# A change to a kernel

A Trainium2 kernel in raw Bass. Each change is traced through the code before it is run; then its result is given, and at the end why.

## The inputs

The reference program's inputs, by name, type and shape:

~~~text
L0_attn_x: float32 [1, 2048, 128]
L0_attn_Wq: float32 [128, 128]
L0_attn_bq: float32 [128]
L0_attn_Wk: float32 [128, 128]
L0_attn_bk: float32 [128]
L0_attn_Wv: float32 [128, 128]
L0_attn_bv: float32 [128]
L0_attn_Wo: float32 [128, 128]
L0_attn_bo: float32 [128]
L0_ffn_router_w: float32 [16, 128]
L0_ffn_gate_up_proj: float32 [16, 128, 256]
L0_ffn_down_proj: float32 [16, 128, 128]
L0_ffn_shared_gate_w: float32 [512, 128]
L0_ffn_shared_up_w: float32 [512, 128]
L0_ffn_shared_down_w: float32 [128, 512]
L0_c: float32 [1, 128]
L0_wmod: float32 [128, 768]
L1_attn_Wk: float32 [128, 16]
L1_attn_Wv: float32 [128, 16]
L1_attn_Wq: float32 [8, 128, 16]
L1_attn_Wp: float32 [128, 128]
L1_attn_bp: float32 [128]
L1_ffn_W_r: float32 [128, 128]
L1_ffn_W_k: float32 [128, 128]
L1_ffn_W_v: float32 [128, 128]
L1_ffn_mu_r: float32 [128]
L1_ffn_mu_k: float32 [128]
L1_c: float32 [1, 128]
L1_wmod: float32 [128, 768]
~~~

## The kernel

This version passes the check below. Parts that the changes do not touch are left out, as marked.

~~~python
import concourse.bass as bass
from concourse import mybir
from contextlib import ExitStack
F32 = mybir.dt.float32
BF16 = mybir.dt.bfloat16
F16 = mybir.dt.float16
U32 = mybir.dt.uint32
I32 = mybir.dt.int32
ALU = mybir.AluOpType
ACT = mybir.ActivationFunctionType
AX = mybir.AxisListType
S = 2048
CH = 512
EPS = 1e-5
NEG = -1e30
LEAD = {(L, u): 5 if L == 0 or u == 7 else 4 if u > 4 else 3 for L, n in ((0, 16), (1, 8)) for u in range(n)}
MOST = (3, 5)
LAG = 1
STORED = (16 * 7, 16 * 5)
LOADED = {"k": 64, "q": 64, "k1": 32, "q1": 32}
LEVEL = 4096.0
PARTS = {("k", c): 2 for c in range(4)} | {("q", 0): 2}
PICKED = (("k", 0), ("q", 0))
PART_OF = {"k": (0, 1, 0), "q": (0, 0, 1)}
GROUPS = ((0, 12, 0, 28), (12, 16, 28, 20))
NT = 48
SLOTS = (16, 8)
UNITS = ([(c, q) for c in range(4) for q in range(4)], [(c, q) for c in range(4) for q in range(2)])
DCOLS = (8, 16)
QUADS = (4, 2)
STEPS0 = 256
PO = {n: i + 1 for i, n in enumerate(("ones", "ex", "mh", "id0", "id", "h0", "va", "cst0", "cst", "idb", "mq0", "mq",
                                      "it0", "it1", "ub0", "xp0", "ub"))}
SCALED = {n: i + 1 for i, n in enumerate(("wo", "bo", "bp", "wp", "wvv", "dn"))}
def kts(L, u):
    return 16 if L == 0 else 4 * (UNITS[1][u][0] + 1)
def first_col(L, u, kt):
    return 0 if L == 0 else max(0, 128 * (kt - 4 * UNITS[1][u][0]))
def score_tiles(L, u):
    if L == 0:
        pairs = [(qt, kb) for kb in range(4) for qt in range(4)] if u == 0 else [(qt, kb) for qt in range(4) for kb in range(4)]
        return [(qt, pair, kb) for qt, kb in pairs for pair in (1, 0)]
    return [(qt, pair, kb) for qt in range(4) for kb in range(UNITS[1][u][0] + 1) for pair in range(2)]
class Plan:
    def __init__(self):
        self.order, self.turn, self.used, self.over, self.full, self.fills = [], {}, {}, {}, {}, {}
        self.slot, self.split_eng, self.xh_prev, self.pv = {}, {}, {}, {}
        self.wide, self.masks = set(), {}
        self.xb = self.pvs = self.s_next = self.t_next = self.tails = 0
        self.xh_key = [None, None]
        self.n_eng = {"dv": 0, "po": 0}
        self.gate = {}
    def stage(self, *a):
        self.order.append(a)
    def take(self, key, bank, over=(), filled=True):
        n = self.used.get(bank, 0)
        self.used[bank] = n + 1
        if filled:
            self.full[key] = self.fills[bank] = self.fills.get(bank, 0) + 1
        self.turn[key] = (bank, n)
        if over:
            self.over[key] = [(b, self.used.get(b, 0)) for b in over]
    def next_t(self):
        self.t_next += 1
        return f"T{(self.t_next - 1) % 3}"
    def norm(self, st, c):
        if st in (0, 3):
            self.xh_prev[st, c] = self.xh_key[c % 2]
        self.stage("norm", st, c)
    def turn_h(self, st, c, bank, over=()):
        self.take(("turn", st, c), bank, over)
        if st in (0, 3):
            self.xh_key[c % 2] = ("turn", st, c)
        self.stage("turn", st, c)
    def project(self, kind, c, bank, half=None):
        self.slot[kind, c] = len(self.slot)
        self.take((kind, c), bank)
        self.stage("project", kind, c, half)
    def split(self, kind, c, eng):
        self.n_eng[eng] += 1
        self.split_eng[kind, c] = (eng, self.n_eng[eng])
        self.stage("split", kind, c)
def make_plan():
    P = Plan()
    loads = []
    def load_slabs():
        while loads:
            kind, c = loads.pop(0)
            if (kind, c) not in PICKED:
                P.stage("load", kind, c, 0)
    def load_rest(*chunks):
        for kind, c in chunks:
            P.stage("load", kind, c, 1)
    def project(kind, c, bank):
        P.project(kind, c, bank)
    def split(kind, c, eng):
        P.split(kind, c, eng)
        loads.append((kind, c))
    later, after, light = {}, {}, {}
    ready = {}
    def at(step, *fns, book=later):
        for fn in fns:
            book.setdefault(step, []).append(fn)
    def at_side(step, *fns):
        at(step, *fns, book=light)
    def beside(key, *a):
        P.take((key,) + a, P.next_t())
        P.stage(key, *a)
    def keep_busy(n, bank="O", over=()):
        P.stage("keep_busy", n, bank, [(b, P.used.get(b, 0)) for b in (bank,) + over])
    def next_s():
        P.s_next += 1
        return f"S{(P.s_next - 1) % 2}"
    def between(key, *a):
        b = next_s()
        P.take((key,) + a, b, (b + "a", b + "b"))
        if key in ("up", "m1"):
            P.gate[(key,) + a] = len(P.gate) + 1
        P.stage(key, *a)
    def project_q(c, half):
        if half == 0:
            P.project("q", c, P.next_t(), half)
        else:
            P.stage("project", "q", c, half)
            P.split("q", c, "po")
            at_side(16 * c + 2, lambda: P.stage("load", "q", c, 0))
    def scaled_weights():
        beside("bias_v")
        P.stage("scale")
        for c in range(4):
            P.xb += 1
            P.stage("bias0", c)
    def route(s, c, wait=3):
        at_side(s, lambda: P.stage("stats", 1, c))
        at_side(s + 0.5, lambda: P.norm(1, c))
        at(s + wait, lambda: P.turn_h(1, c, P.next_t()))
        at(s + wait + 1, lambda: beside("logits", c))
        at_side(s + wait + 1.5, lambda: P.stage("top", c))
        at_side(s + wait + 2, lambda: P.stage("prep", c))
    def sort(s, g):
        t0, t1 = GROUPS[g][:2]
        at(s, lambda: beside("rank", g))
        for i, t in enumerate((1, 1.5, 2, 2.5, 3, 4)):
            at_side(s + t, lambda i=i: P.stage("place", g, i))
        for k, t in enumerate(range(t0, t1)):
            at_side(s + 3 + k / 2, lambda t=t: P.stage("scatter", g, t))
        for k in range(SLOTS[g]):
            at_side(s + 4.5 + k * (0.5 if g else 0.75), lambda k=k: P.stage("fetch", g, k, P.pvs))
        s += 4 + (t1 - t0) // 2
        at_side(s, lambda: P.stage("sorted", g))
        return s + 2
    def experts(s, g, pace):
        n = GROUPS[g][3] // 2
        def m0(p):
            if p < n:
                beside("m0", g, p)
        def m1(p):
            if 0 <= p < n:
                between("m1", g, p)
        def m2(p):
            if 0 <= p < n:
                beside("m2", g, p)
                for k in (2 * p + SLOTS[g], 2 * p + 1 + SLOTS[g]):
                    if k < GROUPS[g][3]:
                        P.stage("fetch", g, k, P.pvs)
        for p in range(n + 2):
            if g:
                at(s + int(pace * p), lambda p=p: (m0(p), m1(p - 1)), lambda p=p: m2(p - 2))
            else:
                at(s + int(pace * p), lambda p=p: (m0(p), m2(p - 2)), lambda p=p: m1(p - 1))
        return s + int(pace * (n + 1)) + 1
    def shared(s, c, apart):
        for bl in range(4):
            at(s + apart * bl, lambda bl=bl: between("up", c, bl))
        at(s + 4 * apart, lambda: between("down", c))
    def setup1(s, c):
        def accept():
            P.stage("accept", c)
            P.stage("stats", 2, c)
        def turn():
            P.turn_h(2, c, P.next_t())
            P.xb += 1
            P.stage("bias1", c)
        def rows():
            for kind in ("q1", "k1"):
                project(kind, c, P.next_t())
            for kind in ("q1", "k1"):
                split(kind, c, "dv")
            load_slabs()
            ready[c] = now[0] + (4 if c == 3 else 3)
        def values():
            beside("v1", c)
            P.stage("v1_copy", c)
        at_side(s, accept)
        at_side(s + 1, lambda: P.norm(2, c))
        late = int(c < 3)
        at(s + 2 + late, turn)
        at(s + 3 + late, rows)
        at(s + 4 + late, values)
    def mix(s, c):
        def turn():
            P.turn_h(3, c, P.next_t())
            at_side(now[0] + 1, lambda: P.stage("mix_x", c))
            at(now[0] + 2, lambda: beside("mix_k", c), lambda: beside("mix_r", c), book=after)
            at(now[0] + 4, lambda: beside("mix_v", c), book=after)
        at_side(s + 1, lambda: P.stage("stats", 3, c))
        at_side(s + 3, lambda: P.norm(3, c))
        at(s + 5, turn, book=after)
    def after_chunk(L, c, t):
        if L == 1:
            mix(t, c)
        elif c < 2:
            route(t + 5, c)
        elif c == 2:
            route(t + 2, 2)
            s = sort(t + 8, 0)
            shared(t + 7, 0, 3)
            s = experts(s, 0, 1)
            for i, wait in enumerate((0, 2, 5)):
                at_side(s + wait, lambda i=i: P.stage("gather", i))
            shared(s - 1, 1, 1)
            setup1(s + 3, 0)
            setup1(s + 5, 1)
            shared(s + 4, 2, 1)
            setup1(s + 9, 2)
        else:
            route(t + 1, 3, 2)
            shared(t + 5, 3, 1)
            s = sort(t + 5, 1)
            s = experts(s, 1, 0.6)
            at_side(s, lambda: P.stage("gather", 3))
            setup1(s + 3, 3)
    P.stage("silu")
    P.stage("stats", 0, 0)
    P.take(("mod", 0), "T2")
# ... lines 236 to 252 left out
    for kind, bank in (("k", "S0a"), ("q", "S0b")):
# ... lines 254 to 262 left out
    def values(c):
        P.take(("v", c), ("O", "T2")[c % 2])
        P.stage("values", c)
# ... lines 266 to 276 left out
    now = [-2]
# ... lines 278 to 282 left out
    def may_begin(L, u):
        return L == 0 or ready.get(UNITS[1][u][0], now[0] + 1) <= now[0]
    def may_score():
        if si[0] >= len(tiles):
            return False
        return may_begin(*tiles[si[0]][:2])
# ... lines 289 to 297 left out
            def neg_turn():
                P.take(("neg", L, u), P.next_t())
                P.stage("neg_turn", L, u)
                out[L, u] = 1
            urgent.append((now[0] + 2, neg_turn))
    def tail(d):
        first = {("o_turn", 0): "O", ("w_turn", 0): "T0", ("o_turn", 1): "O", ("y", 0): "T1", ("w_turn", 1): "T0", ("o_turn", 2): "O"}
# ... lines 305 to 326 left out
        def o_turn():
            (between if L == 1 and u < 6 else beside)("o_turn", L, u)
            if last:
                at(now[0] + (2 if u < 15 else 1), w_turn)
        def w_turn():
            beside("w_turn", L, c)
            at(now[0] + 1, y)
        def y():
            P.take(("y", L, c), P.next_t())
            P.stage("y", L, c, P.xb)
            after_chunk(L, c, now[0])
# ... lines 338 to 371 left out
    def do_light(half=0):
        for k in sorted(k for k in light if k <= now[0] + half):
            for fn in light.pop(k):
                fn()
    def do_later():
        if urgent and urgent[0][0] <= now[0]:
            urgent.pop(0)[1]()
            return
        for book in (later, after):
            k = min(book, default=now[0] + 1)
            if k <= now[0]:
                fn = book[k].pop(0)
                if not book[k]:
                    book.pop(k)
                fn()
                return
    def rate(L, J):
        k = 0
        for J2 in range(J, min(J + 24, len(steps))):
            due = sum(n for n, s0, of in zip(many, starts, units) if s0 - LEAD[of] <= J2 and may_begin(*of))
            k = max(k, -(-(due - si[0]) // (J2 - J + 1)))
        return min(k, MOST[L]) if may_score() else 0
# ... lines 394 to 408 left out
        elif i in (5, 7, 9, 11, 13, 15):
# ... lines 410 to 418 left out
        elif i in (25, 27, 29, 31):
# ... lines 420 to 437 left out
    now[0] = J = 0
    while J < len(steps) + LAG:
        L, u, _ = steps[min(J, len(steps) - 1)]
# ... lines 441 to 480 left out
    def __init__(self, engine, own):
        self.engine, self.own, self.n, self.met = engine, own, 0, {}
    def wait_ge(self, sem, value):
        if self.met.get(sem.name, 0) < value:
            self.engine.wait_ge(sem, value)
            self.met[sem.name] = value
    def tick(self, instruction):
        instruction.then_inc(self.own, 1)
        self.n += 1
    def settle(self):
        self.wait_ge(self.own, self.n)
def adaln_two_layers(nc, A, out):
    ctx = ExitStack()
    P = make_plan()
    order, turn = P.order, P.turn
    with ctx:
        def sb(name, shape, dt=F32):
            return ctx.enter_context(nc.sbuf_tensor(name, shape, dt))
        def pb(name, shape):
            return ctx.enter_context(nc.psum_tensor(name, shape, F32))
        def sem(name):
            return ctx.enter_context(nc.semaphore(name))
# ... lines 503 to 509 left out
        Vf = sb("Vf", [128, 8192])
        V1 = sb("V1", [128, 16, 17])
        xs = sb("xs", [128, 16, 128])
        hT = sb("hT", [128, 1 + S])
        xh = sb("xh", [128, 8, 128])
        PT = [sb(f"PT{i}", [128, 1024]) for i in range(4)]
# ... lines 516 to 547 left out
        XP = sb("XP", [128, 16, 128])
        OH = sb("OH", [128, 16, 16])
# ... lines 550 to 552 left out
        LT = sb("LT", [128, 16, 16])
# ... lines 554 to 558 left out
        sgT, suT = sb("sgT", [128, CH]), sb("suT", [128, CH])
        sdT = sb("sdT", [128, 4, 128])
# ... lines 561 to 581 left out
        Sb = {r: pb(r, [128, 2, CH]) for r in ("S0", "S1")}
        BANK = {r: pb(r, [128, CH])[:, :] for r in ("T0", "T1", "T2", "O")}
# ... lines 584 to 586 left out
        sorted_x = [nc.dram_tensor(f"sorted_x{g}", [GROUPS[g][3] * 128, 128], F32).ap() for g in range(2)]
        sorted_y = [nc.dram_tensor(f"sorted_y{g}", [GROUPS[g][3] * 128, 128], F32).ap() for g in range(2)]
        scratch = {n: nc.dram_tensor(f"rows_{n}", [3, 16 if n == "k1" else 128, S], F16).ap() for n in ("q", "k", "q1", "k1")}
# ... lines 590 to 594 left out
        gf = gB[:, :, :].rearrange("p g n -> p (g n)")
        XS = Vf[:, 0:3584].rearrange("p (i n) -> p i n", n=128)
        ams = [Vf[:, 3584 + CH * i:3584 + CH * i + CH] for i in range(4)]
        bsg, bt = Vf[:, 5632:5632 + CH], Vf[:, 6144:6144 + CH]
        pick = Vf[:, 0:256].bitcast(F16).rearrange("p (k s m) -> p k s m", k=2, s=2)
        hS, tS, acS = ([Vf[:, 6656 + 512 * k + 256 * i:6656 + 512 * k + 256 * i + 256] for i in range(2)] for k in range(3))
        Kf = Ks[:, :, :].rearrange("p a n -> p (a n)")
        mt = Wg[:, 0:10 * CH].rearrange("p (a n) -> p a n", n=CH)
        Wt = ([Wg[:, 384 * i:384 * i + 384] for i in range(SLOTS[0])],
# ... lines 604 to 606 left out
        F_SPLIT = {0: PT[0][:, 0:CH], 1: PT[0][:, CH:], 2: Os[:, 0, :]}
        def split_memory(kind, c):
            n = P.slot[kind, c]
            rows = 16 if kind == "k1" else 128
            if n < 3:
                return n, 0, F_SPLIT[n][0:rows], PT[1 + n][0:rows, 0:512].bitcast(F16).rearrange("p (s n) -> p s n", s=2)
            first = 3 if n % 2 else 4
            return 3 + n % 2, (n - first) // 2, qf[0:rows, n % 2, :], q3[0:rows, n % 2, :, :]
# ... lines 615 to 626 left out
        low_parts = {"dv": sem("low_parts_dv"), "po": sem("low_parts_po")}
# ... lines 628 to 633 left out
        pv_done, masked = sem("pv_done"), sem("masked")
        zero_x, one_hot, positions, expert_rows, score = (sem(n) for n in ("zero_x", "one_hot", "positions", "expert_rows", "score"))
        scattered = [sem("scattered0"), sem("scattered1")]
        gate_made, gate_tanh = sem("gate_made"), sem("gate_tanh")
        w_fetched = [[sem(f"w_fetched{g}_{i}") for i in range(SLOTS[g])] for g in range(2)]
        y_added, inverse, vw_made = (sem(n) for n in ("y_added", "inverse", "vw_made"))
        x_sorted = [[sem(f"x_sorted{g}_{i}") for i in range(GROUPS[g][3] // 4)] for g in range(2)]
# ... lines 641 to 647 left out
        def col(v):
            return v.rearrange("(n a) -> n a", a=1)
        def hc(c, a=0, b=CH):
            return hT[:, 1 + CH * c + a:1 + CH * c + b]
        def x_hat(s, t):
            return XP[:, t, :] if s in (1, 2) else xh[:, t % 8, :]
        def four(c):
            return slice(4 * c, 4 * c + 4)
        def global_unit(L, u):
            return u + 16 * L
        def step_no(L, j):
            return j + STEPS0 * L
        def shift_rows(L, u, h4):
            c, quad = UNITS[L][u]
            if L == 0:
                first = 32 * h4 + 24
                return Qs[first:first + 2, quad, CH * c:CH * c + CH]
            first = 64 * (h4 % 2) + 48
            return Q1[first:first + 2, 2 * quad + h4 // 2, CH * c:CH * c + CH]
        def tile(v, j):
            return v[:, 128 * j:128 * j + 128]
        def late_loads():
            return ((woT[:, :], A["L0_attn_Wo"]),
                    (boB[:, :], A["L0_attn_bo"].partition_broadcast(128)),
                    (bpB[:, :], A["L1_attn_bp"].partition_broadcast(128)),
                    (rwT[:, :], A["L0_ffn_router_w"]),
                    (sgT[:, :], A["L0_ffn_shared_gate_w"]), (suT[:, :], A["L0_ffn_shared_up_w"]),
                    (sdT[:, :, :], A["L0_ffn_shared_down_w"].rearrange("(b f) h -> f b h", f=128)),
                    (wk1[:, :], A["L1_attn_Wk"]), (wv1[:, :], A["L1_attn_Wv"]),
                    (wq1[:, :], A["L1_attn_Wq"].rearrange("c d q -> c (d q)")),
                    (wp1[:, :], A["L1_attn_Wp"]),
                    (wr[:, :], A["L1_ffn_W_r"]), (wkk[:, :], A["L1_ffn_W_k"]), (wvv[:, :], A["L1_ffn_W_v"]),
                    (mur[:, :], col(A["L1_ffn_mu_r"])), (muk[:, :], col(A["L1_ffn_mu_k"])))
        LD_W1 = 16 * 18
        def w_of(g, k):
            return Wt[g][k % SLOTS[g]]
        def two_before(g, p):
            return (g, p - 2) if p >= 2 else (0, GROUPS[0][3] // 2 - 2 + p) if g else None
        def two_tiles(v):
            return v.rearrange("p (k n) -> p k n", k=2)
        def pe_program(e):
            pe = Program(e, None)
            def opened(key):
                b, n = turn[key]
                pe.wait_ge(bank_free[b], n)
                for other, m in P.over.get(key, ()):
                    pe.wait_ge(bank_free[other], m)
                return BANK[b], bank_full[b]
            def done(key):
                b, n = turn[key]
                pe.wait_ge(bank_free[b], n + 1)
            def rows_in(c, quad, kb):
                for kind, chunk in (("k", kb), ("q", c)):
                    if chunk == 0 and quad == 0:
                        done(("pick", kind))
                    else:
                        pe.wait_ge(rows_loaded[kind, chunk, int(quad > 0 and (kind, chunk) in PARTS)], LOADED[kind])
            for name, *a in order:
# ... lines 706 to 825 left out
                elif name == "neg_turn":
                    L, u = a
                    U = global_unit(L, u)
# ... lines 829 to 835 left out
                elif name == "st":
# ... lines 837 to 844 left out
                    U = global_unit(L, u)
# ... lines 846 to 948 left out
                    for j in range(4):
                        m = e.matmul(bank[:, 16 * j:16 * j + 16], hc(c, 128 * j, 128 * j + 128), rwT[:, :], start=True, stop=True)
                    m.then_inc(full, 1)
                elif name == "up":
                    c, bl = a
                    done(("turn", 1, c))
                    pe.wait_ge(ld_w1, LD_W1)
                    _, full = opened(("up", c, bl))
                    two = Sb[turn["up", c, bl][0]]
                    e.matmul(two[:, 0, :], sgT[:, 128 * bl:128 * bl + 128], hc(c), start=True, stop=True).then_inc(gate_made, 1)
                    e.matmul(two[:, 1, :], suT[:, 128 * bl:128 * bl + 128], hc(c), start=True, stop=True).then_inc(full, 1)
                elif name == "down":
                    (c,) = a
                    bank, full = opened(("down", c))
                    pe.wait_ge(po_scaled, SCALED["dn"])
                    for bl in range(4):
                        done(("up", c, bl))
                        for j in range(4):
                            first = bl == 0 and j == 0
                            m = e.matmul(bank[:, 128 * j:128 * j + 128], ams[bl][:, 128 * j:128 * j + 128], sdT[:, bl, :], start=first, stop=True,
                                         skip_group_check=not first)
                    m.then_inc(full, 1)
                elif name == "rank":
                    (g,) = a
# ... lines 973 to 988 left out
                    for k in range(2):
                        m = e.transpose(bank[:, 128 * k:128 * k + 128], XS[:, 2 * p + k, :], idf[:, :])
                    m.then_inc(full, 1)
                elif name == "m1":
                    g, p = a
                    _, full = opened(("m1", g, p))
                    two = Sb[turn["m1", g, p][0]]
                    done(("m0", g, p))
                    for k in range(2):
                        i = 2 * p + k
                        pe.wait_ge(w_fetched[g][i % SLOTS[g]], 16 * (i // SLOTS[g] + 1))
                    for h in range(2):
                        for k in range(2):
                            m = e.matmul(two[:, h, 128 * k:128 * k + 128], w_of(g, 2 * p + k)[:, 128 * h:128 * h + 128],
                                         hS[p % 2][:, 128 * k:128 * k + 128], start=True, stop=True)
                        m.then_inc((gate_made, full)[h], 1)
                elif name == "m2":
                    g, p = a
                    bank, full = opened(("m2", g, p))
                    done(("m1", g, p))
                    for k in range(2):
                        m = e.matmul(bank[:, 128 * k:128 * k + 128], acS[p % 2][:, 128 * k:128 * k + 128], w_of(g, 2 * p + k)[:, 256:384],
                                     start=True, stop=True)
# ... lines 1012 to 1032 left out
        def dv_program(e):
            dv = Program(e, dv_own)
            def filled(key):
                b, n = turn[key]
                dv.wait_ge(bank_full[b], P.full[key])
                return BANK[b], bank_free[b]
            def done(key):
                b, n = turn[key]
                dv.wait_ge(bank_free[b], n + 1)
            def passed(key):
                b, n = turn[key]
                dv.wait_ge(bank_full[b], P.full[key])
# ... lines 1045 to 1050 left out
            for k, kind in enumerate(("k", "q")):
                for j, part in enumerate(PART_OF[kind]):
                    to = pick[:, k, part].rearrange("p (h two r) -> p h two r", h=2, two=2)[:, :, :, 8 * j:8 * j + 8]
                    e.tensor_copy(to, heads).then_inc(picks_made, 1)
            ups = []
            for name, *a in order:
                if name == "silu":
                    dv.wait_ge(ld_c, 32)
# ... lines 1059 to 1126 left out
                        e.tensor_tensor(parts[:, 1, :], f, parts[:, 0, :], ALU.subtract).then_inc(low_parts["dv"], 1)
# ... lines 1128 to 1183 left out
                elif name == "neg":
# ... lines 1185 to 1187 left out
                    U = global_unit(L, u)
# ... lines 1189 to 1231 left out
                    dv.tick(e.tensor_tensor(OH[:, ts, :], wv_, b4(wm[:, :].unsqueeze(2)), ALU.is_equal))
                    dv.settle()
                    e.tensor_copy(OHb[:, ts, :], OH[:, ts, :]).then_inc(one_hot, 1)
                elif name == "up":
                    c, bl = a
                    if ups:
                        done(("up",) + ups[-1])
                    ups.append((c, bl))
                    two = Sb[turn["up", c, bl][0]]
                    dv.wait_ge(gate_tanh, P.gate["up", c, bl])
                    dv.tick(e.scalar_tensor_tensor(bt, bsg, 1.0, two[:, 0, :], ALU.add, ALU.mult))
                    dv.settle()
                    if c > 0:
                        passed(("down", c - 1))
                    _, free = filled(("up", c, bl))
                    e.tensor_tensor(ams[bl], two[:, 1, :], bt, ALU.mult).then_inc(free, 1)
                elif name == "down":
                    (c,) = a
                    bank, free = filled(("down", c))
                    xv = xs[:, four(c), :]
                    e.tensor_tensor(xv, xv, bank.rearrange("p (t n) -> p t n", t=4), ALU.add).then_inc(free, 1)
                elif name == "place":
                    g, part = a
                    t0, t1, i0, ni = GROUPS[g]
# ... lines 1256 to 1292 left out
                        dv.tick(e.tensor_scalar(ef[:, 0:ni], ef[:, 0:ni], 15.0, 128.0, ALU.min, ALU.mult))
                        dv.settle()
                        e.tensor_copy(idxu[:, i0:i0 + ni], ef[:, 0:ni]).then_inc(expert_rows, 1)
                elif name == "m1":
                    g, p = a
                    two = Sb[turn["m1", g, p][0]]
                    tv = tS[p % 2]
                    dv.wait_ge(gate_tanh, P.gate["m1", g, p])
                    dv.tick(e.scalar_tensor_tensor(tv, tv, 1.0, two[:, 0, 0:256], ALU.add, ALU.mult))
                    dv.settle()
                    if two_before(g, p):
                        passed(("m2",) + two_before(g, p))
                    _, free = filled(("m1", g, p))
                    e.tensor_tensor(acS[p % 2], two[:, 1, 0:256], tv, ALU.mult).then_inc(free, 1)
                elif name == "accept":
                    (c,) = a
                    xv = xs[:, four(c), :]
                    dv.wait_ge(y_gathered[c], 64)
                    done(("down", c))
                    dv.tick(e.tensor_tensor(XP[:, four(c), :], XP[:, four(c), :], gB[:, 1, :].unsqueeze(1).to_broadcast([128, 4, 128]), ALU.mult))
                    dv.settle()
                    dv.tick(e.tensor_tensor(xv, xv, XP[:, four(c), :], ALU.add))
                elif name == "v1_copy":
                    (c,) = a
                    bank, free = filled(("v1", c))
                    dv.wait_ge(late_made, 1)
                    e.tensor_copy(V1[:, four(c), 0:16], bank.rearrange("p (t n) -> p t n", t=4)[:, :, 0:16]).then_inc(free, 1)
                elif name == "mix_x":
                    (c,) = a
# ... lines 1322 to 1333 left out
                elif name == "mix_v":
# ... lines 1335 to 1339 left out
                    if c == 3:
                        done(("mix_v", c))
                        xv = xs[:, four(c), :]
                        e.tensor_tensor(xv, xv, mt[:, s + 4, :].rearrange("p (t n) -> p t n", t=4), ALU.add).then_inc(mix_out, 1)
        def ac_program(e):
            ac = Program(e, None)
            def filled(key):
                b, n = turn[key]
                ac.wait_ge(bank_full[b], P.full[key])
                return BANK[b], bank_free[b]
            def done(key):
                b, n = turn[key]
                ac.wait_ge(bank_free[b], n + 1)
            def passed(key):
                b, n = turn[key]
                ac.wait_ge(bank_full[b], P.full[key])
            e.dma_start(cc[:, 0:1], A["L0_c"].rearrange("a n -> n a")).then_inc(ld_c, 16)
            e.dma_start(cc[:, 1:2], A["L1_c"].rearrange("a n -> n a")).then_inc(ld_c, 16)
            e.dma_start(wm_sb[0][:, 0:256], A["L0_wmod"][:, 0:256]).then_inc(ld_wa, 16)
            ups = []
            for name, *a in order:
                if name == "silu":
                    ac.wait_ge(ld_c, 32)
                    e.activation(csg[:, :], cc[:, :], ACT.Tanh, scale=0.5).then_inc(silu_half, 1)
                elif name == "squares":
                    (l,) = a
                    if l == 0:
                        ac.wait_ge(ld_w0, 64)
                    else:
                        ac.wait_ge(ld_w1, LD_W1)
                    for i, w in enumerate(((wkT, wqT), (wk1, wq1))[l]):
                        e.activation(squares[:, i, 0:w.shape[1]], w[:, :], ACT.Square, scale=128.0 ** 0.5, accum_out=wsq[:, l, i:i + 1]).then_inc(squares_ready, 1)
                elif name == "turn":
                    s, c = a
# ... lines 1374 to 1410 left out
                elif name == "neg_turn":
                    L, u = a
                    bank, free = filled(("neg", L, u))
                    U = global_unit(L, u)
# ... lines 1415 to 1417 left out
                elif name == "st":
                    L, j, u, kt, pair = a
                    J = step_no(L, j)
# ... lines 1421 to 1459 left out
                elif name == "os":
                    L, u = a
                    U = global_unit(L, u)
# ... lines 1463 to 1486 left out
                elif name == "logits":
                    (c,) = a
                    bank, free = filled(("logits", c))
                    if c:
                        ac.wait_ge(one_hot, c)
                    e.activation(lg, bank[:, 0:64].rearrange("p (t n) -> p t n", t=4), ACT.Copy).then_inc(free, 1)
                elif name == "prep":
                    (c,) = a
                    ac.wait_ge(one_hot, c + 1)
                    e.activation(half_score[:, four(c)], lm[:, four(c)], ACT.Tanh, scale=0.5).then_inc(score, 1)
                elif name == "rank":
                    (g,) = a
                    bank, free = filled(("rank", g))
                    if g:
                        ac.wait_ge(expert_rows, g)
                    e.activation(rk[:, :], bank[:, 0:208], ACT.Copy).then_inc(free, 1)
                elif name == "up":
                    c, bl = a
                    ac.wait_ge(gate_made, P.gate["up", c, bl])
                    if ups:
                        done(("up",) + ups[-1])
                    ups.append((c, bl))
                    e.activation(bsg, Sb[turn["up", c, bl][0]][:, 0, :], ACT.Tanh, scale=0.5).then_inc(gate_tanh, 1)
                elif name == "m0":
                    g, p = a
                    bank, free = filled(("m0", g, p))
                    if two_before(g, p):
                        passed(("m1",) + two_before(g, p))
                    e.activation(hS[p % 2], bank[:, 0:256], ACT.Copy).then_inc(free, 1)
                elif name == "m1":
                    g, p = a
                    ac.wait_ge(gate_made, P.gate["m1", g, p])
                    if two_before(g, p):
                        done(("m1",) + two_before(g, p))
                    e.activation(tS[p % 2], Sb[turn["m1", g, p][0]][:, 0, 0:256], ACT.Tanh, scale=0.5).then_inc(gate_tanh, 1)
                elif name == "m2":
                    g, p = a
                    bank, free = filled(("m2", g, p))
                    e.activation(XS[:, 2 * p:2 * p + 2, :], two_tiles(bank[:, 0:256]), ACT.Copy, scale=0.5).then_inc(free, 1)
                elif name == "mix_x":
                    (c,) = a
# ... lines 1528 to 1531 left out
                    if c >= 2:
                        done(("mix_v", c - 2))
                        ac.wait_ge(mix_out, c - 1)
                    ac.wait_ge(late_made, 4)
                    ac.wait_ge(po_const, PO["h0"])
                    done(("m2", 0, GROUPS[0][3] // 2 - 1))
                    e.activation(mt[:, s + 1, :], hc(c), ACT.Copy, scale=muk[:, 0:1]).then_inc(mix_x_act, 1)
# ... lines 1539 to 1547 left out
        def po_program(e):
            po = Program(e, po_own)
            def done(key):
                b, n = turn[key]
                po.wait_ge(bank_free[b], n + 1)
            def passed(key):
                b, n = turn[key]
                po.wait_ge(bank_full[b], P.full[key])
# ... lines 1556 to 1568 left out
            for name, *a in order:
# ... lines 1570 to 1583 left out
                        e.tensor_tensor(parts[:, 1, :], f, parts[:, 0, :], ALU.subtract).then_inc(low_parts["po"], 1)
# ... lines 1585 to 1694 left out
                elif name == "neg":
                    L, u = a
                    po.wait_ge(neg_max, global_unit(L, u) + 1)
                    U = global_unit(L, u)
# ... lines 1699 to 1745 left out
                    po.tick(e.tensor_scalar(sv, sv, 0.5, 0.5, ALU.mult, ALU.add))
                    po.settle()
                    e.tensor_tensor(hv, hv, sv.unsqueeze(2).to_broadcast([128, 4, 128]), ALU.mult).then_inc(prepared, 1)
                elif name == "scatter":
                    g, t = a
                    po.wait_ge(positions, g + 1)
                    po.wait_ge(zero_x, 32)
                    po.wait_ge(prepared, t // 4 + 1)
                    e.indirect_dma_start(out=sorted_x[g], out_offset=off(posu[:, t:t + 1]), in_=XP[:, t, :], in_offset=None).then_inc(scattered[g], 16)
                elif name == "gather":
                    (c,) = a
                    g = c // 3
                    po.wait_ge(y_stored[g], STORED[g])
                    po.wait_ge(scattered[g], 16 * (GROUPS[g][1] - GROUPS[g][0]))
                    for t in range(4 * c, 4 * c + 4):
                        e.indirect_dma_start(out=XP[:, t, :], out_offset=None, in_=sorted_y[g],
# ... lines 1762 to 1774 left out
        def sp_program(e):
            sp = Program(e, None)
            def done(key):
                b, n = turn[key]
                sp.wait_ge(bank_free[b], n + 1)
            def passed(key):
                b, n = turn[key]
                sp.wait_ge(bank_full[b], P.full[key])
# ... lines 1783 to 1791 left out
            for name, *a in order:
# ... lines 1793 to 1835 left out
                elif name == "neg_turn":
                    L, u = a
                    U = global_unit(L, u)
# ... lines 1839 to 1876 left out
        def _(e):
            sp_program(e)
        @block.tensor
        def _(e):
            pe_program(e)
        @block.vector
        def _(e):
            dv_program(e)
        @block.scalar
        def _(e):
            ac_program(e)
        @block.gpsimd
        def _(e):
            po_program(e)
_TURNED = ('L0_attn_Wq', 'L0_attn_Wk', 'L0_attn_Wv', 'L0_attn_Wo', 'L0_ffn_router_w', 'L0_ffn_shared_gate_w',
           'L0_ffn_shared_up_w', 'L0_ffn_shared_down_w', 'L1_ffn_W_r', 'L1_ffn_W_k', 'L1_ffn_W_v')
def kernel(**inputs):
# ... lines 1894 to 1902 left out
    for name in given:
# ... lines 1904 to 1910 left out
        args[name] = nc.dram_tensor(f"in_{name}", a.shape, _mybir.dt.from_np(a.dtype), kind="ExternalInput").ap()
    o = nc.dram_tensor("out_0", (1, 2048, 128), _mybir.dt.float32, kind="ExternalOutput").ap()
# ... lines 1913 to 1916 left out
~~~

## The check

Each version is built for the chip and then run in the instruction-level simulator with its race detector on. The run must end, and the outputs must be finite and agree with the reference within bounds. A version can fail by a data race, a semaphore race, a deadlock, NaN or inf, wrong values, a read of memory that it has not written, or a refusal by the build. The simulator fills memory that was never written with NaN and refuses most reads of bytes that still belong to an earlier tile. The race detector takes semaphore waits and drains, with what follows from them, as order. Queue order serves between TensorE's matmuls and transposes, except in the row-tile case below; on another engine it does not order a compute instruction's write after an earlier compute instruction's read, whatever the distance. It also counts as data races, when nothing orders them, two engines on one PSUM bank and 32-partition quadrant, reads included; two matmuls from different row tiles of one tiling mode into one bank and quadrant; and two Pool instructions in which different Q7 cores both read or both write the same 16 partitions, the cores being counted from each operand's start partition. A wait on an engine's compute instruction covers its earlier compute instructions. Most reads of SBUF or PSUM bytes last written under another tensor's name are refused, padding included.

## Change 1, to the kernel above

~~~diff
--- before.py
+++ after.py
@@ -114,8 +114,6 @@
     def between(key, *a):
         b = next_s()
         P.take((key,) + a, b, (b + "a", b + "b"))
-        if key in ("up", "m1"):
-            P.gate[(key,) + a] = len(P.gate) + 1
         P.stage(key, *a)
     def project_q(c, half):
         if half == 0:
@@ -149,30 +147,37 @@
         s += 4 + (t1 - t0) // 2
         at_side(s, lambda: P.stage("sorted", g))
         return s + 2
-    def experts(s, g, pace):
+    def gated(*a):
+        def gate():
+            P.gate[a] = len(P.gate) + 1
+            beside("gate", *a)
+        return [gate, lambda: beside("lift", *a)]
+    def experts(s, g, per, then):
         n = GROUPS[g][3] // 2
-        def m0(p):
+        def m2(p):
+            beside("m2", g, p)
+            for k in (2 * p + SLOTS[g], 2 * p + 1 + SLOTS[g]):
+                if k < GROUPS[g][3]:
+                    P.stage("fetch", g, k, P.pvs)
+        pieces = []
+        for p in range(n + 2):
             if p < n:
-                beside("m0", g, p)
-        def m1(p):
-            if 0 <= p < n:
-                between("m1", g, p)
-        def m2(p):
-            if 0 <= p < n:
-                beside("m2", g, p)
-                for k in (2 * p + SLOTS[g], 2 * p + 1 + SLOTS[g]):
-                    if k < GROUPS[g][3]:
-                        P.stage("fetch", g, k, P.pvs)
-        for p in range(n + 2):
-            if g:
-                at(s + int(pace * p), lambda p=p: (m0(p), m1(p - 1)), lambda p=p: m2(p - 2))
-            else:
-                at(s + int(pace * p), lambda p=p: (m0(p), m2(p - 2)), lambda p=p: m1(p - 1))
-        return s + int(pace * (n + 1)) + 1
+                pieces.append(lambda p=p: beside("m0", g, p))
+            if 0 <= p - 1 < n:
+                pieces += gated("m1", g, p - 1)
+            if 0 <= p - 2 < n:
+                pieces.append(lambda p=p: m2(p - 2))
+        pieces[-1] = lambda: (m2(n - 1), then(now[0] + 1))
+        for i, piece in enumerate(pieces):
+            at(s + i // per, piece)
     def shared(s, c, apart):
-        for bl in range(4):
-            at(s + apart * bl, lambda bl=bl: between("up", c, bl))
-        at(s + 4 * apart, lambda: between("down", c))
+        pieces = []
+        for half in range(2):
+            for bl in range(4):
+                pieces += gated("up", c, bl, half)
+            pieces += [lambda j=j: beside("down", c, j) for j in (2 * half, 2 * half + 1)]
+        for i, piece in enumerate(pieces):
+            at(s + int(i * apart), piece)
     def setup1(s, c):
         def accept():
             P.stage("accept", c)
@@ -211,25 +216,24 @@
             mix(t, c)
         elif c < 2:
             route(t + 5, c)
+            shared(t + 10, c, 2)
         elif c == 2:
             route(t + 2, 2)
             s = sort(t + 8, 0)
-            shared(t + 7, 0, 3)
-            s = experts(s, 0, 1)
-            for i, wait in enumerate((0, 2, 5)):
-                at_side(s + wait, lambda i=i: P.stage("gather", i))
-            shared(s - 1, 1, 1)
-            setup1(s + 3, 0)
-            setup1(s + 5, 1)
-            shared(s + 4, 2, 1)
-            setup1(s + 9, 2)
+            shared(t + 9, 2, 0.5)
+            def gather(s):
+                for i, wait in enumerate((0, 2, 4)):
+                    at_side(s + wait, lambda i=i: P.stage("gather", i))
+                    setup1(s + (3, 5, 8)[i], i)
+            experts(s, 0, 2, gather)
         else:
             route(t + 1, 3, 2)
-            shared(t + 5, 3, 1)
             s = sort(t + 5, 1)
-            s = experts(s, 1, 0.6)
-            at_side(s, lambda: P.stage("gather", 3))
-            setup1(s + 3, 3)
+            shared(t + 6, 3, 0.4)
+            def gather(s):
+                at_side(s, lambda: P.stage("gather", 3))
+                setup1(s + 3, 3)
+            experts(s, 1, 3, gather)
     P.stage("silu")
     P.stage("stats", 0, 0)
     P.take(("mod", 0), "T2")
@@ -595,9 +599,9 @@
         gf = gB[:, :, :].rearrange("p g n -> p (g n)")
         XS = Vf[:, 0:3584].rearrange("p (i n) -> p i n", n=128)
         ams = [Vf[:, 3584 + CH * i:3584 + CH * i + CH] for i in range(4)]
-        bsg, bt = Vf[:, 5632:5632 + CH], Vf[:, 6144:6144 + CH]
+        gates = Vf[:, 5632:7168].rearrange("p (k v n) -> p k v n", k=2, v=3)
         pick = Vf[:, 0:256].bitcast(F16).rearrange("p (k s m) -> p k s m", k=2, s=2)
-        hS, tS, acS = ([Vf[:, 6656 + 512 * k + 256 * i:6656 + 512 * k + 256 * i + 256] for i in range(2)] for k in range(3))
+        hS, acS = ([Vf[:, 7168 + 512 * k + 256 * i:7168 + 512 * k + 256 * i + 256] for i in range(2)] for k in range(2))
         Kf = Ks[:, :, :].rearrange("p a n -> p (a n)")
         mt = Wg[:, 0:10 * CH].rearrange("p (a n) -> p a n", n=CH)
         Wt = ([Wg[:, 384 * i:384 * i + 384] for i in range(SLOTS[0])],
@@ -634,7 +638,7 @@
         pv_done, masked = sem("pv_done"), sem("masked")
         zero_x, one_hot, positions, expert_rows, score = (sem(n) for n in ("zero_x", "one_hot", "positions", "expert_rows", "score"))
         scattered = [sem("scattered0"), sem("scattered1")]
-        gate_made, gate_tanh = sem("gate_made"), sem("gate_tanh")
+        gated = sem("gated")
         w_fetched = [[sem(f"w_fetched{g}_{i}") for i in range(SLOTS[g])] for g in range(2)]
         y_added, inverse, vw_made = (sem(n) for n in ("y_added", "inverse", "vw_made"))
         x_sorted = [[sem(f"x_sorted{g}_{i}") for i in range(GROUPS[g][3] // 4)] for g in range(2)]
@@ -683,6 +687,8 @@
             return Wt[g][k % SLOTS[g]]
         def two_before(g, p):
             return (g, p - 2) if p >= 2 else (0, GROUPS[0][3] // 2 - 2 + p) if g else None
+        def gate_buffers(a):
+            return [gates[:, P.gate[tuple(a)] % 2, i, :] for i in range(3)]
         def two_tiles(v):
             return v.rearrange("p (k n) -> p k n", k=2)
         def pe_program(e):
@@ -949,24 +955,20 @@
                     for j in range(4):
                         m = e.matmul(bank[:, 16 * j:16 * j + 16], hc(c, 128 * j, 128 * j + 128), rwT[:, :], start=True, stop=True)
                     m.then_inc(full, 1)
-                elif name == "up":
-                    c, bl = a
+                elif name in ("gate", "lift") and a[0] == "up":
+                    _, c, bl, half = a
                     done(("turn", 1, c))
                     pe.wait_ge(ld_w1, LD_W1)
-                    _, full = opened(("up", c, bl))
-                    two = Sb[turn["up", c, bl][0]]
-                    e.matmul(two[:, 0, :], sgT[:, 128 * bl:128 * bl + 128], hc(c), start=True, stop=True).then_inc(gate_made, 1)
-                    e.matmul(two[:, 1, :], suT[:, 128 * bl:128 * bl + 128], hc(c), start=True, stop=True).then_inc(full, 1)
+                    bank, full = opened((name,) + tuple(a))
+                    w = sgT if name == "gate" else suT
+                    e.matmul(bank[:, 0:256], w[:, 128 * bl:128 * bl + 128], hc(c, 256 * half, 256 * half + 256), start=True, stop=True).then_inc(full, 1)
                 elif name == "down":
-                    (c,) = a
-                    bank, full = opened(("down", c))
+                    c, j = a
+                    bank, full = opened(("down", c, j))
                     pe.wait_ge(po_scaled, SCALED["dn"])
+                    pe.wait_ge(gated, P.gate["up", c, 3, j // 2])
                     for bl in range(4):
-                        done(("up", c, bl))
-                        for j in range(4):
-                            first = bl == 0 and j == 0
-                            m = e.matmul(bank[:, 128 * j:128 * j + 128], ams[bl][:, 128 * j:128 * j + 128], sdT[:, bl, :], start=first, stop=True,
-                                         skip_group_check=not first)
+                        m = e.matmul(bank[:, 0:128], ams[bl][:, 128 * j:128 * j + 128], sdT[:, bl, :], start=bl == 0, stop=bl == 3)
                     m.then_inc(full, 1)
                 elif name == "rank":
                     (g,) = a
@@ -989,23 +991,21 @@
                     for k in range(2):
                         m = e.transpose(bank[:, 128 * k:128 * k + 128], XS[:, 2 * p + k, :], idf[:, :])
                     m.then_inc(full, 1)
-                elif name == "m1":
-                    g, p = a
-                    _, full = opened(("m1", g, p))
-                    two = Sb[turn["m1", g, p][0]]
+                elif name in ("gate", "lift"):
+                    _, g, p = a
+                    bank, full = opened((name,) + tuple(a))
                     done(("m0", g, p))
+                    w0 = 128 * int(name == "lift")
                     for k in range(2):
                         i = 2 * p + k
                         pe.wait_ge(w_fetched[g][i % SLOTS[g]], 16 * (i // SLOTS[g] + 1))
-                    for h in range(2):
-                        for k in range(2):
-                            m = e.matmul(two[:, h, 128 * k:128 * k + 128], w_of(g, 2 * p + k)[:, 128 * h:128 * h + 128],
-                                         hS[p % 2][:, 128 * k:128 * k + 128], start=True, stop=True)
-                        m.then_inc((gate_made, full)[h], 1)
+                        m = e.matmul(bank[:, 128 * k:128 * k + 128], w_of(g, i)[:, w0:w0 + 128], hS[p % 2][:, 128 * k:128 * k + 128],
+                                     start=True, stop=True)
+                    m.then_inc(full, 1)
                 elif name == "m2":
                     g, p = a
                     bank, full = opened(("m2", g, p))
-                    done(("m1", g, p))
+                    pe.wait_ge(gated, P.gate["m1", g, p])
                     for k in range(2):
                         m = e.matmul(bank[:, 128 * k:128 * k + 128], acS[p % 2][:, 128 * k:128 * k + 128], w_of(g, 2 * p + k)[:, 256:384],
                                      start=True, stop=True)
@@ -1052,7 +1052,6 @@
                 for j, part in enumerate(PART_OF[kind]):
                     to = pick[:, k, part].rearrange("p (h two r) -> p h two r", h=2, two=2)[:, :, :, 8 * j:8 * j + 8]
                     e.tensor_copy(to, heads).then_inc(picks_made, 1)
-            ups = []
             for name, *a in order:
                 if name == "silu":
                     dv.wait_ge(ld_c, 32)
@@ -1232,24 +1231,11 @@
                     dv.tick(e.tensor_tensor(OH[:, ts, :], wv_, b4(wm[:, :].unsqueeze(2)), ALU.is_equal))
                     dv.settle()
                     e.tensor_copy(OHb[:, ts, :], OH[:, ts, :]).then_inc(one_hot, 1)
-                elif name == "up":
-                    c, bl = a
-                    if ups:
-                        done(("up",) + ups[-1])
-                    ups.append((c, bl))
-                    two = Sb[turn["up", c, bl][0]]
-                    dv.wait_ge(gate_tanh, P.gate["up", c, bl])
-                    dv.tick(e.scalar_tensor_tensor(bt, bsg, 1.0, two[:, 0, :], ALU.add, ALU.mult))
-                    dv.settle()
-                    if c > 0:
-                        passed(("down", c - 1))
-                    _, free = filled(("up", c, bl))
-                    e.tensor_tensor(ams[bl], two[:, 1, :], bt, ALU.mult).then_inc(free, 1)
                 elif name == "down":
-                    (c,) = a
-                    bank, free = filled(("down", c))
-                    xv = xs[:, four(c), :]
-                    e.tensor_tensor(xv, xv, bank.rearrange("p (t n) -> p t n", t=4), ALU.add).then_inc(free, 1)
+                    c, j = a
+                    bank, free = filled(("down", c, j))
+                    xv = xs[:, 4 * c + j, :]
+                    e.tensor_tensor(xv, xv, bank[:, 0:128], ALU.add).then_inc(free, 1)
                 elif name == "place":
                     g, part = a
                     t0, t1, i0, ni = GROUPS[g]
@@ -1293,22 +1279,11 @@
                         dv.tick(e.tensor_scalar(ef[:, 0:ni], ef[:, 0:ni], 15.0, 128.0, ALU.min, ALU.mult))
                         dv.settle()
                         e.tensor_copy(idxu[:, i0:i0 + ni], ef[:, 0:ni]).then_inc(expert_rows, 1)
-                elif name == "m1":
-                    g, p = a
-                    two = Sb[turn["m1", g, p][0]]
-                    tv = tS[p % 2]
-                    dv.wait_ge(gate_tanh, P.gate["m1", g, p])
-                    dv.tick(e.scalar_tensor_tensor(tv, tv, 1.0, two[:, 0, 0:256], ALU.add, ALU.mult))
-                    dv.settle()
-                    if two_before(g, p):
-                        passed(("m2",) + two_before(g, p))
-                    _, free = filled(("m1", g, p))
-                    e.tensor_tensor(acS[p % 2], two[:, 1, 0:256], tv, ALU.mult).then_inc(free, 1)
                 elif name == "accept":
                     (c,) = a
                     xv = xs[:, four(c), :]
                     dv.wait_ge(y_gathered[c], 64)
-                    done(("down", c))
+                    done(("down", c, 3))
                     dv.tick(e.tensor_tensor(XP[:, four(c), :], XP[:, four(c), :], gB[:, 1, :].unsqueeze(1).to_broadcast([128, 4, 128]), ALU.mult))
                     dv.settle()
                     dv.tick(e.tensor_tensor(xv, xv, XP[:, four(c), :], ALU.add))
@@ -1356,7 +1331,6 @@
             e.dma_start(cc[:, 0:1], A["L0_c"].rearrange("a n -> n a")).then_inc(ld_c, 16)
             e.dma_start(cc[:, 1:2], A["L1_c"].rearrange("a n -> n a")).then_inc(ld_c, 16)
             e.dma_start(wm_sb[0][:, 0:256], A["L0_wmod"][:, 0:256]).then_inc(ld_wa, 16)
-            ups = []
             for name, *a in order:
                 if name == "silu":
                     ac.wait_ge(ld_c, 32)
@@ -1500,25 +1474,23 @@
                     if g:
                         ac.wait_ge(expert_rows, g)
                     e.activation(rk[:, :], bank[:, 0:208], ACT.Copy).then_inc(free, 1)
-                elif name == "up":
-                    c, bl = a
-                    ac.wait_ge(gate_made, P.gate["up", c, bl])
-                    if ups:
-                        done(("up",) + ups[-1])
-                    ups.append((c, bl))
-                    e.activation(bsg, Sb[turn["up", c, bl][0]][:, 0, :], ACT.Tanh, scale=0.5).then_inc(gate_tanh, 1)
+                elif name == "gate":
+                    bank, free = filled((name,) + tuple(a))
+                    if P.gate[tuple(a)] > 2:
+                        ac.wait_ge(gated, P.gate[tuple(a)] - 2)
+                    tanh, gate, _ = gate_buffers(a)
+                    e.activation(tanh, bank[:, 0:256], ACT.Tanh, scale=0.5)
+                    e.activation(gate, bank[:, 0:256], ACT.Copy).then_inc(free, 1)
+                elif name == "lift":
+                    bank, free = filled((name,) + tuple(a))
+                    _, _, lift = gate_buffers(a)
+                    e.activation(lift, bank[:, 0:256], ACT.Copy).then_inc(free, 1)
                 elif name == "m0":
                     g, p = a
                     bank, free = filled(("m0", g, p))
                     if two_before(g, p):
-                        passed(("m1",) + two_before(g, p))
+                        passed(("lift", "m1") + two_before(g, p))
                     e.activation(hS[p % 2], bank[:, 0:256], ACT.Copy).then_inc(free, 1)
-                elif name == "m1":
-                    g, p = a
-                    ac.wait_ge(gate_made, P.gate["m1", g, p])
-                    if two_before(g, p):
-                        done(("m1",) + two_before(g, p))
-                    e.activation(tS[p % 2], Sb[turn["m1", g, p][0]][:, 0, 0:256], ACT.Tanh, scale=0.5).then_inc(gate_tanh, 1)
                 elif name == "m2":
                     g, p = a
                     bank, free = filled(("m2", g, p))
@@ -1746,6 +1718,24 @@
                     po.tick(e.tensor_scalar(sv, sv, 0.5, 0.5, ALU.mult, ALU.add))
                     po.settle()
                     e.tensor_tensor(hv, hv, sv.unsqueeze(2).to_broadcast([128, 4, 128]), ALU.mult).then_inc(prepared, 1)
+                elif name == "lift":
+                    tanh, gate, lift = gate_buffers(a)
+                    done((name,) + tuple(a))
+                    if a[0] == "up":
+                        _, c, bl, half = a
+                        to = ams[bl][:, 256 * half:256 * half + 256]
+                        if c:
+                            passed(("down", c - 1, 2 * half + 1))
+                    else:
+                        _, g, p = a
+                        to = acS[p % 2]
+                        if two_before(g, p):
+                            passed(("m2",) + two_before(g, p))
+                    po.tick(e.tensor_tensor(tanh, tanh, gate, ALU.mult))
+                    po.settle()
+                    po.tick(e.tensor_tensor(tanh, tanh, gate, ALU.add))
+                    po.settle()
+                    e.tensor_tensor(to, tanh, lift, ALU.mult).then_inc(gated, 1)
                 elif name == "scatter":
                     g, t = a
                     po.wait_ge(positions, g + 1)
~~~

### Trace

1. The diff in order.
- `between`: no longer records `P.gate`. Its banks are still S0/S1.
- `gated`, `experts`, `shared`: expert and shared products become single-bank pieces on T0..T2 through `beside`.
- `after_chunk`: `shared` for chunks 0 and 1 moves to `t + 10`; gather and setup hang on the last `m2`.
- Memory: `gates = Vf[:, 5632:7168]`, `hS` at 7168, `acS` at 7680; `bsg`, `bt`, `tS` go.
- Semaphore `gated` replaces `gate_made` and `gate_tanh`.
- PE: `gate`, `lift`, `down` per (c, j), `m2` waits on `gated`.
- DV: `up` and `m1` go; `down` handles one tile; `accept` waits on `("down", c, 3)`.
- ACT: `gate` and `lift` copy PSUM to SBUF. Pool: `lift` does three `tensor_tensor`.

2. Layout. 5632 + 2·3·256 = 7168. `hS` takes 7168..7680 and `acS` 7680..8192, exactly the end of `Vf`. `XS` ends at 3584 and `ams` at 5632. The pieces are disjoint, and no allocation grows.

3. Piece order in `experts`. For n = 14: p=0 gives m0(0); p=1 gives m0(1), gate(0), lift(0); p=2 gives m0(2), gate(1), lift(1), m2(0); p=15 gives m2(13) alone. `pieces[-1]` is therefore m2(n-1), and its replacement calls the same `m2` and then `then`. The total is 56 pieces, 28 keys at two per key. For g=1, n = 10. Closures bind `p=p`, and `gated` captures its own `a`, so no late binding is wrong.

4. Does numbering of `P.gate` match the increments of `gated`? A number is taken at each gate; the increment comes at each lift. They match if gates and lifts alternate over the whole plan. Chunks 0 and 1 use keys t+10..t+48. Chunk 2 uses t+9..t+18, and group 0 starts at (t+8)+4+6+2 = t+20. Chunk 3: its last lift is piece 17, key t+6+int(6.8) = t+12; pieces 18 and 19 are downs at t+13; group 1 starts at (t+5)+4+2+2 = t+13. `do_later` takes the smallest key and pops that list from the front, so a backlog keeps the order within the `later` book. Lift n is the n-th increment.

5. Buffer reuse. Gate 1 uses half 1, gate 2 half 0, gate 3 half 1 again. ACT first does `ac.wait_ge(gated, P.gate[tuple(a)] - 2)`, here ≥ 1, which is Pool's last instruction of lift 1. That instruction reads `tanh` and `lift`; the earlier read of `gate` precedes it and was settled. For a middle one, gate 40 waits for 38, the same parity. The lift copy has no wait of its own, but follows its gate's wait on ACT. WAR closes for all three buffers.

6. Pool reads. `done((name,) + tuple(a))` waits for ACT's lift copy on `bank_free`. A wait on that instruction covers the earlier Tanh and Copy, though Tanh carries no increment. The gate bank is freed by Copy, which likewise covers Tanh's read before PE refills. Each Pool step is ticked and settled before the dependent one; the last signals `gated`. All operands are fp32 SBUF at partition 0 over 128 partitions, so cores keep their own partitions. The Trainium skill's GPSIMD page bars PSUM, and ACT has moved the data out.

7. Destinations. `ams[bl]` half for c>0 waits `passed(("down", c - 1, 2 * half + 1))`; PE's down(…, 1) covers j=0 and down(…, 3) covers j=2. `acS[p % 2]` waits for m2(p-2): lift(q) is in iteration q+1, while m2(q-2) is in iteration q. For g=1, p=0 the predecessor is (0, 12). `hS[p % 2]` waits for `("lift", "m1")` two before; lift(p-2) is in iteration p-1, ahead of m0(p), and covers the gate matmuls before it. All waits point backward.

8. PE. `down` waits for `gated` of (c, 3, j // 2), the fourth lift of its half; earlier ones are covered. Its four matmuls are one group, start at bl=0 and stop at bl=3, into 128 columns of one T bank. Tile j reads token columns 128j of `ams`, and halves 0 and 1 hold j 0,1 and 2,3. `m2` waits for `gated` of its pair. The gate and lift matmuls write two 128-column blocks, each with start=True; nothing accumulates after, so clearing bits is harmless, as the Trainium skill's PSUM page says data is not cleared.

9. Values. Before: (tanh + 1)·gate·lift. After: tanh·gate + gate, times lift. Equal up to rounding. The 0.5 in `m2` stays; the scaling `dn` is unchanged.

10. Residual `xs`. Down(c, j) adds into tile 4c+j. Its matmul descends from turn(1, c), hence from norm and stats on that chunk, so earlier readers are finished. `accept` waits for j=3, and DV's previous three are covered. Each T bank is freed once per fill: gate, lift, m0, m2 by ACT, down by DV. `bank_full` is incremented once per piece.

11. Could the earlier start meet missing inputs? For c=0, turn(1) is at t+8, before t+10; chunk 2 has t+5 before t+9; chunk 3 t+4 before t+6. `ld_w1` covers `sgT`, `suT`, `sdT`. The `scale` stage is in `scaled_weights`, with `bias0`; its call is left out, but `y` carries the `P.xb` it advances, so it plausibly precedes after_chunk.

12. Could the earlier writes hit live `Vf` data? The previous plan wrote `ams` and `bt` from t+7 of chunk 2, with chunk 3's attention still running and no wait on PV. Data read throughout layer 0 would already have clashed. Startup users such as `pick` lie before chunk 0's tail. A user ending between chunks 0 and 2 cannot be excluded: the lines with `Vf`'s other readers are left out. Nothing printed shows one.

13. Could group 0 slip behind group 1's `sorted`? Group 0's last key is t+47; `sorted` for group 1 is near t+75. The slack is 28 steps. The popping rate per step is in left-out lines; two pops per step would be ample. No printed failure follows.

14. `hT`: turn(2, c) comes after the group's last `m2`, later in key order than that chunk's gate and lift matmuls, and ACT's write waits for PE's turn, which covers them. Removed S-bank uses leave `o_turn` taking its own counts through `next_s`.

15. Weighing. No certain fault was found. The riskiest new access is Pool's read of `tanh`, `gate` and `lift` against ACT's next writes; it is closed by `ac.wait_ge(gated, P.gate[tuple(a)] - 2)` and Pool's `done`. Residual risks are an early reader of `Vf`, and a plan backlog that would deadlock. The forecast is a pass.

Verdict before the run: it passes the check (chance of passing: 72 in 100).

### Result

The version passed the check.

## Why change 1 passed

A near version deadlocked:

~~~text
DeadlockException: Deadlock detected!
simulate(): machine quiescent with 16 timeline(s) still parked — deadlock:
  Core 0: PL waits for SP, SP waits for ACT, ACT waits for PE, PE waits for PL.
  Core 0: PL is stuck at I-16383 (EventSemaphore, just before kernel.py:1749): y_stored1 (Sem242) is 64 and must be >= 80. SP I-771 (DMACopy, kernel.py:1853) would add 16, but SP is stuck at it.
  Core 0: SP is stuck at I-771 (DMACopy, kernel.py:1853): free_T0 (Sem110) is 470 and must be >= 471. ACT I-14955 (Activation, kernel.py:1495) would add 1, but ACT is stuck at it; 56 more instructions would add to it.
[cut]
~~~

From that version to this one:

~~~diff
--- before.py
+++ after.py
@@ -153,5 +153,5 @@
             beside("gate", *a)
         return [gate, lambda: beside("lift", *a)]
-    def experts(s, g, per):
+    def experts(s, g, per, then):
         n = GROUPS[g][3] // 2
         def m2(p):
@@ -168,7 +168,7 @@
             if 0 <= p - 2 < n:
                 pieces.append(lambda p=p: m2(p - 2))
+        pieces[-1] = lambda: (m2(n - 1), then(now[0] + 1))
         for i, piece in enumerate(pieces):
             at(s + i // per, piece)
-        return s + len(pieces) // per + 1
     def shared(s, c, apart):
         pieces = []
@@ -222,15 +222,17 @@
             s = sort(t + 8, 0)
             shared(t + 9, 2, 0.5)
-            s = experts(s, 0, 2)
-            for i, wait in enumerate((0, 2, 4)):
-                at_side(s + wait, lambda i=i: P.stage("gather", i))
-                setup1(s + (3, 5, 8)[i], i)
+            def gather(s):
+                for i, wait in enumerate((0, 2, 4)):
+                    at_side(s + wait, lambda i=i: P.stage("gather", i))
+                    setup1(s + (3, 5, 8)[i], i)
+            experts(s, 0, 2, gather)
         else:
             route(t + 1, 3, 2)
             s = sort(t + 5, 1)
             shared(t + 6, 3, 0.4)
-            s = experts(s, 1, 3)
-            at_side(s, lambda: P.stage("gather", 3))
-            setup1(s + 3, 3)
+            def gather(s):
+                at_side(s, lambda: P.stage("gather", 3))
+                setup1(s + 3, 3)
+            experts(s, 1, 3, gather)
     P.stage("silu")
     P.stage("stats", 0, 0)
~~~

The easiest break is the place of `gather` in Pool's program. It waits for `y_stored[g]` to reach `STORED[g]`, so the last `m2` needs every earlier lift, and Pool must issue those lifts first. Expert pieces sit in the `later` book, where `do_later` stages one callback per call and a backlog can push them past their keys. `gather` sits in the `light` book, which `do_light` empties whenever a key is due.

The near version fixed the gather's key in advance: for group 1, `s + len(pieces) // per + 1` is s + 14, while the last of the 40 pieces has key s + 13. A small backlog is therefore enough to put the gather ahead of remaining lifts.

The message shows that cycle. Pool stops with `y_stored1` at 64 of 80, SP's store waits for `free_T0`, ACT waits for PE, and PE waits for Pool, likely on `gated` from a lift queued behind the gather.

Here `pieces[-1] = lambda: (m2(n - 1), then(now[0] + 1))` books the gather only once the last `m2` is staged. Front popping keeps all lifts before it. The rule comes from the code and the message: a wait on an in-order program must not precede, on that engine, the work that satisfies it. The pass is the simulator's; no chip run is shown.

The trace in hindsight. The outcome was forecast correctly, but the decisive line was only described: step 3 notes that `pieces[-1]` calls `then`, without testing why the gather needs it. Step 7's "All waits point backward" was never tested on the gather's `y_stored` wait. Step 13 asked about group 0 against group 1's `sorted`, and step 15 left "a plan backlog that would deadlock" open.

Step 11 is false at "chunk 3 t+4": `route(t + 1, 3, 2)` puts the turn at t+3; t+4 is the logits. It is still before t+6. Step 8's "two 128-column blocks" holds only for the expert pieces: for `up`, gate and lift are each one matmul over `bank[:, 0:256]`, which is equally safe.

Steps 11 (`scaled_weights`), 12 (other `Vf` readers) and 13 (popping rate) rested on left-out lines. The result settles those doubts for the checked run. Steps 4 to 8 close the buffer and count risks.

To carry over. When work is staged from a queue that can fall behind, check that a stage that waits for its result cannot come, on the waiting engine, ahead of that engine's own part of the work; booking it from the actual staging of the last piece, not from a step computed ahead, ensures that here.
